# A change to a kernel

A Trainium2 kernel in raw Bass. Each change is traced through the code before it is run; then its result is given, and at the end why.

## The inputs

From the reference program:

~~~python
kernel_name = 'mk_seq_preln_d1_jaxref_r8_f91847'
_drawn_inputs = setup_inputs
def setup_inputs(seed: int=0):
    np.random.seed(seed)
    _w = jnp.asarray
    def _L0_attn_setup():
        import jax, jax.numpy as jnp
        import numpy as np
        H = 8
        LN_EPS = 1e-05
        key = jax.random.key(seed)
        ks = jax.random.split(key, 4)
        B, S, D = (4, 256, 128)
        x = jax.random.normal(ks[0], (B, S, D), dtype=jnp.float32)
        sc = 1.0 / np.sqrt(D)
        Wq = jax.random.normal(ks[1], (D, D), dtype=jnp.float32) * sc
        Wk = jax.random.normal(ks[2], (D, D), dtype=jnp.float32) * sc
        Wv = jax.random.normal(ks[3], (D, D * H), dtype=jnp.float32) * sc
        return {'x': x, 'Wq': Wq, 'bq': jnp.zeros((D,), jnp.float32), 'Wk': Wk, 'bk': jnp.zeros((D,), jnp.float32), 'Wv': Wv, 'bv': jnp.zeros((D * H,), jnp.float32), 'gamma': jnp.ones((D,), jnp.float32), 'beta': jnp.zeros((D,), jnp.float32)}
    _L0_attn_in = _L0_attn_setup()
    def _L0_ffn_setup():
        import jax, jax.numpy as jnp
        import numpy as np
        E = 8
        TOP_K = 2
        D = 128
        DFF = 4 * D
        key = jax.random.key(seed)
        ks = jax.random.split(key, 6)
        b, s = (4, 128)
        x = jax.random.normal(ks[0], (b, s, D), dtype=jnp.float32)
        centroids = jax.random.normal(ks[1], (E, D), dtype=jnp.float32)
        W1 = jax.random.normal(ks[2], (E, D, DFF), dtype=jnp.float32) * (1.0 / np.sqrt(D))
        b1 = jax.random.normal(ks[3], (E, DFF), dtype=jnp.float32) * 0.01
        W2 = jax.random.normal(ks[4], (E, DFF, D), dtype=jnp.float32) * (1.0 / np.sqrt(DFF))
        b2 = jax.random.normal(ks[5], (E, D), dtype=jnp.float32) * 0.01
        return {'x': x, 'centroids': centroids, 'W1': W1, 'b1': b1, 'W2': W2, 'b2': b2}
    _L0_ffn_in = _L0_ffn_setup()
    _d = {'L0_attn_x': _L0_attn_in['x'], 'L0_attn_Wq': _L0_attn_in['Wq'], 'L0_attn_bq': _L0_attn_in['bq'], 'L0_attn_Wk': _L0_attn_in['Wk'], 'L0_attn_bk': _L0_attn_in['bk'], 'L0_attn_Wv': _L0_attn_in['Wv'], 'L0_attn_bv': _L0_attn_in['bv'], 'L0_attn_gamma': _L0_attn_in['gamma'], 'L0_attn_beta': _L0_attn_in['beta'], 'L0_ffn_centroids': _L0_ffn_in['centroids'], 'L0_ffn_W1': _L0_ffn_in['W1'], 'L0_ffn_b1': _L0_ffn_in['b1'], 'L0_ffn_W2': _L0_ffn_in['W2'], 'L0_ffn_b2': _L0_ffn_in['b2']}
    _x0 = _d['L0_attn_x']
    _d['L0_attn_x'] = jax.random.normal(jax.random.fold_in(jax.random.key(seed), 1), (32, 256, 128), dtype=_x0.dtype)
    del _x0
    return _d
def setup_inputs(seed=0):
    import zlib
    import numpy as np
    out = dict(_drawn_inputs(seed))
    spreads = {'L0_attn_bq': (0.0, 0.1),
     'L0_attn_bk': (0.0, 0.8),
     'L0_attn_bv': (0.0, 0.1),
     'L0_attn_gamma': (1.0, 0.2),
     'L0_attn_beta': (0.0, 0.1)}
    factors = {'L0_ffn_b1': 8.0, 'L0_ffn_b2': 8.0}
    for name, (base, spread) in spreads.items():
        noise = np.random.default_rng([zlib.crc32(name.encode()), seed]).standard_normal(out[name].shape)
        drawn = base * np.exp(spread * noise) if base else spread * noise
        out[name] = jnp.asarray(drawn.astype(out[name].dtype))
    for name, factor in factors.items():
        out[name] = (out[name] * factor).astype(out[name].dtype)
    return out
~~~

## The kernel

This version passes the check below. Parts that the changes do not touch are left out, as marked.

~~~python
from contextlib import ExitStack
import concourse.bass as bass
from concourse import mybir
ALU = mybir.AluOpType
ACT = mybir.ActivationFunctionType
AX = mybir.AxisListType
F32 = mybir.dt.float32
F32R = mybir.dt.float32r
BF16 = mybir.dt.bfloat16
I32 = mybir.dt.int32
U32 = mybir.dt.uint32
P = 128
B, S, D = 32, 256, 128
H = 8
DK = D // H
EPS = 1e-5
TILES = B * S // P
PAIR = 2
RING = 4
M_ROW = 96
E = 8
DFF = 4 * D
FC = DFF // P
TOP_K = 2
SLOTS = 512
ROWS = B * S
REGION = ROWS + SLOTS
FFN_TILES = (ROWS * TOP_K + E * (SLOTS - 1)) // SLOTS
WIDTH = D + 2
def build(nc, x_in, Wq, bq, Wk, bk, Wv, bv, gamma, beta, cent, W1, b1, W2, b2, out):
    with ExitStack() as ctx:
        def sb(name, shape, dt=F32):
            return ctx.enter_context(nc.sbuf_tensor(name, shape, dt))
        def sem(name):
            return ctx.enter_context(nc.semaphore(name))
        X1 = sb("X1", [P, TILES, D])
        q_stack = [sb(f"q_stack{n}", [P, H, S], F32R) for n in range(RING)]
        k_stack = [sb(f"k_stack{n}", [P, H, S], F32R) for n in range(RING)]
        probs = [sb(f"probs{n}", [P, H, 2, S]) for n in range(2)]
        v_aug = [sb(f"v_aug{n}", [P, 4, H, 32]) for n in range(2)]
        q_hi = [sb(f"q_hi{n}", [P, 512], F32R) for n in range(2)]
        q_lo = [sb(f"q_lo{n}", [P, 512], F32R) for n in range(2)]
        k_hi = [sb(f"k_hi{n}", [P, 512], F32R) for n in range(2)]
        k_lo = [sb(f"k_lo{n}", [P, 512], F32R) for n in range(2)]
        xnT = [sb(f"xnT{n}", [P, 512]) for n in range(2)]
        z = sb("z", [P, 4, D])
        row_max = [sb(f"row_max{n}", [P, 2, H]) for n in range(2)]
        neg_maxT = [sb(f"neg_maxT{n}", [H, S], F32R) for n in range(2)]
        att = [sb(f"att{n}", [P, 2, 8, 32]) for n in range(2)]
        rden = [sb(f"rden{n}", [P, 2, 8]) for n in range(2)]
        att_n = [sb(f"att_n{n}", [P, 2, 8, DK]) for n in range(2)]
# ... lines 52 to 54 left out
        neg_mean = sb("neg_mean", [P, 4])
# ... lines 56 to 67 left out
        bv_s = sb("bv_s", [P, D])
        bq_c = sb("bq_c", [P, 1])
        bk_c = sb("bk_c", [P, 1])
        gamma_c = sb("gamma_c", [P, 1])
# ... lines 72 to 92 left out
        before = sb("before", [P, P], BF16)
# ... lines 94 to 119 left out
        pad_start = sb("pad_start", [P, E], I32)
        pad_rows = sb("pad_rows", [P, SLOTS // P, WIDTH])
        slots = nc.dram_tensor("slots", (E * REGION + SLOTS, WIDTH), F32).ap()
        b_all = sb("b_all", [P, E, FC + 1])
        b_cur = [sb(f"b_cur{n}", [P, FC + 1]) for n in range(4)]
        tick = [sb(f"tick{n}", [P, 1]) for n in range(2)]
        gate_row = [sb(f"gate_row{n}", [P, SLOTS // P, 2]) for n in range(4)]
        y_tile = [sb(f"y_tile{n}", [P, SLOTS // P, WIDTH]) for n in range(4)]
        ps_max = [ctx.enter_context(nc.psum_tensor(f"ps_max{n}", [P, 2, S], F32)) for n in range(2)]
        ps_st = [ctx.enter_context(nc.psum_tensor(f"ps_st{n}", [P, 2, S], F32)) for n in range(2)]
        ps_av = ctx.enter_context(nc.psum_tensor("ps_av", [P, 2, S], F32))
        ps_proj = ctx.enter_context(nc.psum_tensor("ps_proj", [P, 512], F32))
        ps_mv = ctx.enter_context(nc.psum_tensor("ps_mv", [P, 512], F32))
        ps_route = ctx.enter_context(nc.psum_tensor("ps_route", [P, 512], F32))
# ... lines 134 to 140 left out
        mv_ready = sem("mv_ready")
        var_ready = sem("var_ready")
        rstd_ready = sem("rstd_ready")
        shift_ready, shift2_ready = sem("shift_ready"), sem("shift2_ready")
        z_ready = sem("z_ready")
        zT_ready = sem("zT_ready")
        xnT_ready = sem("xnT_ready")
        q_proj, k_proj, v_proj = sem("q_proj"), sem("k_proj"), sem("v_proj")
        q_hi_ready, q_lo_ready = sem("q_hi_ready"), sem("q_lo_ready")
        k_hi_ready, k_lo_ready = sem("k_hi_ready"), sem("k_lo_ready")
        v_ready = sem("v_ready")
        stack_placed = [sem(f"stack_placed{n}") for n in range(RING)]
# ... lines 153 to 169 left out
        y_loaded = [sem(f"y_loaded{n}") for n in range(4)]
# ... lines 171 to 196 left out
        GATING = 13
        def wait(eng, s, value):
            if not isinstance(value, int) or value > 0:
                eng.wait_ge(s, value)
        class Period:
            def __init__(self, i, r):
                self.i, self.r, self.fixed = i, r, isinstance(i, int)
                self.odd = r % 2 == 1
            def batch(self, lag):
                o = self.r - lag
                b = self.i * 4 + o
                if self.fixed and not 0 <= b < B:
                    return None
                return b, self.i + o // 4, o % 4
            def pair(self, lead):
                o = self.r + lead
                assert o % 2 == 0
                n = self.i * 2 + o // 2
                if self.fixed and not 0 <= n < B // 2:
                    return None
                return n, (o // 2) % 2
        def same_parity(t, lead):
            return t.i + (t.r + lead) // 4
        def periods(eng, body):
            for j in range(-4, 12):
                body(Period(j // 4, j % 4))
            with eng.Fori(3, 7) as i:
                for r in range(4):
                    body(Period(i, r))
            for j in range(28, 40):
                body(Period(j // 4, j % 4))
        def cols(t, first, count):
            pattern = "p h t s -> p (h t s)" if len(t.shape) == 4 else "p h s -> p (h s)"
            return t[:].rearrange(pattern)[:, first * 512:(first + count) * 512]
        w1_raw = [cols(probs[0], n, 1) for n in range(2)]
        w2_raw = [cols(probs[0], 2 + n, 1) for n in range(2)]
        h_f32 = [cols(probs[1], n, 1) for n in range(2)]
        oT = [cols(probs[1], 2 + n, 1) for n in range(2)]
        res = [cols(probs[1], 4 + n, 1) for n in range(2)]
        w1_hi = [cols(q_stack[0], n, 1) for n in range(2)]
        w2_hi = [cols(q_stack[0], 2 + n, 1) for n in range(2)]
        w1_lo = [cols(q_stack[1], n, 1) for n in range(2)]
        w2_lo = [cols(q_stack[1], 2 + n, 1) for n in range(2)]
        y_hi = [cols(q_stack[2], n, 1) for n in range(2)]
        y_lo = [cols(q_stack[2], 2 + n, 1) for n in range(2)]
        h_hi = [[cols(k_stack[n], f, 1) for f in range(FC)] for n in range(2)]
        h_lo = [[cols(k_stack[2 + n], f, 1) for f in range(FC)] for n in range(2)]
        ps_h = [ps_st[n][:].rearrange("p a s -> p (a s)") for n in range(2)] + [ps_proj[:], ps_mv[:]]
        ps_o = [ps_max[n][:].rearrange("p a s -> p (a s)") for n in range(2)]
        ps_y = ps_av[:].rearrange("p a s -> p (a s)")
        ps_t = ps_route[:]
        class Step:
            def __init__(self, i, r):
                self.i, self.r, self.fixed = i, r, isinstance(i, int)
            def tile(self, lead):
                o = self.r + lead
                n = self.i * 4 + o
                if self.fixed and not 0 <= n < FFN_TILES:
                    return None
                return n, self.i + o // 4, o % 4
        def steps(eng, body):
            last = (FFN_TILES - 3) // 4
            for t in range(-2, 4):
                body(Step(t // 4, t % 4))
            with eng.Fori(1, last) as i:
                for r in range(4):
                    body(Step(i, r))
            for t in range(4 * last, FFN_TILES + 2):
                body(Step(t // 4, t % 4))
        def since(n, back):
            return not isinstance(n, int) or n >= back
        def loads(i, r, ring):
            return 16 * (i + 1) if ring == 4 else 16 * (i * 2 + r // 2 + 1)
        def tile_of(n, c):
            return X1[:, bass.ds(n * 4 + c, 1), :].rearrange("p o d -> p (o d)")
        def pad(eng, experts):
            for e in experts:
                start = eng.value_load(pad_start[0:1, e:e + 1], min_val=e * REGION, max_val=e * REGION + ROWS)
                eng.dma_start(slots[bass.ds(start, SLOTS), :].rearrange("(c p) w -> p c w", p=P),
                              pad_rows[:]).then_inc(padded, 16)
        block = ctx.enter_context(nc.Block())
        @block.sync
        def _(sp):
            xt = x_in.rearrange("b (c p) d -> p (b c) d", p=P)
            out_t = out.rearrange("b (c p) d -> p (b c) d", p=P)
            def load_x(n, par):
                sp.dma_start(X1[:, bass.ds(n * 4, 4), :], xt[:, bass.ds(n * 4, 4), :]).then_inc(x_loaded[par], 16)
            load_x(0, 0)
            sp.dma_start(cent_raw[:], cent).then_inc(cent_loaded, 16)
            sp.dma_start(gamma_c[:], gamma.rearrange("(p o) -> p o", o=1)).then_inc(norm_loaded, 16)
            sp.dma_start(beta_c[:], beta.rearrange("(p o) -> p o", o=1)).then_inc(norm_loaded, 16)
            sp.dma_start(Wq_raw[:], Wq).then_inc(qk_loaded, 16)
            sp.dma_start(bq_c[:], bq.rearrange("(h d o) -> d h o", h=H, o=1), allow_slow_non_contiguous=True).then_inc(qk_loaded, 16)
            sp.dma_start(Wk_raw[:], Wk).then_inc(qk_loaded, 16)
            sp.dma_start(bk_c[:], bk.rearrange("(h d o) -> d h o", h=H, o=1), allow_slow_non_contiguous=True).then_inc(qk_loaded, 16)
            load_x(1, 1)
            sp.dma_start(Wv_raw[:], Wv).then_inc(v_loaded, 16)
            sp.dma_start(bv_raw[:], bv.rearrange("(o n) -> o n", o=1).broadcast_to([P, D * H])).then_inc(v_loaded, 16)
            def body(t):
                if not t.odd:
                    p = t.pair(4)
                    if p and not (t.fixed and p[0] < 2):
                        wait(sp, bn_ready, 4 * (p[0] - 1))
                        load_x(*p)
                nb = t.batch(-1)
                if nb:
                    b, bi, slot = nb
                    n = bi * 2 + slot // 2
                    par = (slot // 2) % 2
                    wait(sp, q_lo_ready, n + 1)
                    wait(sp, k_lo_ready, n + 1)
                    if t.fixed and b < RING:
                        sp.wait_ge(q_rest_ready, b + 1)
                        sp.wait_ge(k_rest_ready, b + 1)
                    wait(sp, st_ready, 8 * b - 24)
                    half = slice((slot % 2) * S, (slot % 2) * S + S)
                    for part, (qs, ks) in enumerate(((q_hi, k_hi), (q_lo, k_hi), (q_hi, k_lo))):
                        for stack, src in ((q_stack, qs), (k_stack, ks)):
                            sp.dma_start(
                                stack[slot][part * DK:(part + 1) * DK, :, :].rearrange("p h s -> p (h s)").bitcast(F32),
                                src[par][:, half].bitcast(F32)).then_inc(stack_placed[slot], 16)
                nb = t.batch(4)
                if nb:
                    b = nb[0]
                    wait(sp, x1_ready, b + 1)
                    sp.dma_start(out_t[:, bass.ds(b * 2, 2), :], X1[:, bass.ds(b * 2, 2), :]).then_inc(x1_stored, 16)
            for f in range(FC):
                sp.dma_start(b_all[:, :, f:f + 1], b1.rearrange("e (f p o) -> f p e o", p=P, o=1)[f],
# ... lines 325 to 329 left out
            def load_w(n, i, r, w, dst, loaded, free):
                e = sp.value_load(table[0:1, bass.ds(n, 1), 1:2].rearrange("p a b -> p (a b)"), min_val=0, max_val=E - 1)
                if since(n, 2):
                    sp.wait_ge(free, n - 1)
                sp.dma_start(dst(r % 2), w[bass.ds(e, 1)].rearrange(
                    "e d f -> d (e f)" if w is W1 else "e (f p) d -> p (e f) d", p=P)).then_inc(loaded[r % 2], 16)
            def load_w1(n, i, r):
                load_w(n, i, r, W1, lambda par: w1_raw[par], w1_loaded, w1_lo_ready)
            def load_w2(n, i, r):
                load_w(n, i, r, W2, lambda par: w2_raw[par].rearrange("p (f d) -> p f d", f=FC), w2_loaded, w2_lo_ready)
# ... lines 340 to 342 left out
            load_w1(1, 0, 1)
            sp.dma_start(slots.rearrange("(c p) w -> p c w", p=P)[:, E * REGION // P:, :], pad_rows[:]).then_inc(padded, 16)
            def load(t):
                if t.tile(2):
                    n, i, r = t.tile(2)
                    row = sp.value_load(table[0:1, bass.ds(n, 1), 0:1].rearrange("p a b -> p (a b)"), min_val=0, max_val=E * REGION)
                    if not since(n, 1):
                        sp.wait_ge(padded, 16 * (E + 1))
                        for m in range(2):
                            for k in range(TOP_K):
                                sp.wait_ge(scattered[m][k], 64 * B // 4)
                    if since(n, 4):
                        sp.wait_ge(yT2_psum, n - 3)
                        sp.wait_ge(gate_row_ready, n - 3)
                    sp.dma_start(y_tile[r][:], slots[bass.ds(row, SLOTS), :].rearrange("(c p) w -> p c w", p=P)).then_inc(y_loaded[r], 16)
                    if since(n, 2):
                        load_w1(n, i, r)
                if t.tile(1) and since(t.tile(1)[0], 1):
                    load_w2(*t.tile(1))
            steps(sp, load)
        @block.gpsimd
        def _(pool):
# ... lines 365 to 369 left out
            def set_stack(n):
                pool.memset(k_stack[n][:].bitcast(F32), 1.0).then_inc(k_rest_ready, 1)
            def set_v_and_route():
                for n in range(2):
                    pool.memset(v_aug[n][:], 1.0).then_inc(v_rest_ready, 1)
                pool.iota(expert_i[:], pattern=[[1, E]], base=0, channel_multiplier=0).then_inc(iota_ready, 1)
                pool.iota(region_i[:], pattern=[[REGION, E]], base=0, channel_multiplier=0).then_inc(iota_ready, 1)
                pool.iota(token_i[:], pattern=[[P, 4]], base=0, channel_multiplier=1).then_inc(iota_ready, 1)
                pool.iota(tile_i[:], pattern=[[1, FFN_TILES]], base=0, channel_multiplier=0).then_inc(iota_ready, 1)
                pool.memset(ones_bf[:], 1.0).then_inc(route_const, 1)
                pool.memset(ones_e[:], 1.0).then_inc(route_const, 1)
                pool.memset(picked[:], 0.0).then_inc(route_const, 1)
                pool.memset(pad_rows[:], 0.0).then_inc(route_const, 1)
                pool.memset(tick[0][:], 0.0).then_inc(route_const, 1)
                pool.wait_ge(route_const, 5)
                pool.affine_select(out=before[:], in_=ones_bf[:], compare_op=ALU.is_gt, fill=0.0, base=0,
                                   pattern=[[1, P]], channel_multiplier=-1).then_inc(route_const, 1)
                pool.memset(pad_rows[:, :, D + 1].bitcast(I32), 2 * ROWS).then_inc(route_const, 1)
            def body(t):
                ln1 = None if t.odd else t.pair(4)
                ln2 = t.pair(-5) if t.odd else None
                if ln1:
                    wait(pool, var_ready, ln1[0] + 1)
                    wait(pool, z_ready, ln1[0])
                    pool.tensor_tensor(rstd[:], var_e[:], minus_half[:], ALU.pow).then_inc(rstd_ready, 1)
                    wait(pool, rstd_ready, ln1[0] + 1)
                    pool.tensor_tensor(shift[:], neg_mean[:], rstd[:], ALU.mult).then_inc(shift_ready, 1)
                if t.fixed and t.i == -1:
                    set_stack(t.r)
                    if t.r == RING - 1:
                        set_v_and_route()
                nb = t.batch(3)
                if nb:
                    b, bi, slot = nb
                    par = slot % 2
                    wait(pool, rden_ready, b + 1)
                    pool.tensor_tensor(att_n[par][:], att[par][:, :, :, 0:DK],
                                       rden[par][:].unsqueeze(3).to_broadcast([P, 2, 8, DK]),
                                       ALU.mult).then_inc(att_n_ready, 1)
                    wait(pool, att_n_ready, b + 1)
                    xs = X1[:, bass.ds(b * 2, 2), :]
                    pool.tensor_tensor(xs, xs, att_n[par][:].rearrange("p g m d -> p g (m d)"),
                                       ALU.add).then_inc(x1_ready, 1)
                if ln2:
                    wait(pool, var2_ready, ln2[0] + 1)
                    wait(pool, y_ready, ln2[0])
                    pool.tensor_tensor(rstd2[:], var2[:], minus_half[:], ALU.pow).then_inc(rstd2_ready, 1)
                    wait(pool, rstd2_ready, ln2[0] + 1)
                    pool.tensor_tensor(shift2[:], neg_mean2[:], rstd2[:], ALU.mult).then_inc(shift2_ready, 1)
                k, pr = (1, t.pair(-9)) if t.odd else (0, t.pair(-8))
                if pr and not t.odd:
                    wait(pool, slots_known, pr[0] + 1)
                    wait(pool, ticked, pr[0])
                    pool.tensor_tensor(tick[1][:], tick[0][:], tick[0][:], ALU.add).then_inc(ticked, 1)
                if pr:
                    n, par_s = pr
                    for c in range(4):
                        pool.indirect_dma_start(slots, bass.IndirectOffsetOnAxis(slot_idx[par_s][:, k, c:c + 1], 0),
                                                y_row[par_s][k][:, c, :], None).then_inc(scattered[par_s][k], 16)
            periods(pool, body)
# ... lines 430 to 433 left out
            def expert(t):
                if t.tile(1):
                    n, i, r = t.tile(1)
                    e = pool.value_load(table[0:1, bass.ds(n, 1), 1:2].rearrange("p a b -> p (a b)"), min_val=0, max_val=E - 1)
                    if since(n, 4):
                        pool.wait_ge(oT_ready, n - 3)
                    pool.wait_ge(b_loaded, 16 * (FC + 1))
                    pool.tensor_copy(b_cur[r][:], b_all[:, bass.ds(e, 1), :].rearrange("p a b -> p (a b)")).then_inc(b_ready, 1)
                if t.tile(0):
                    n, i, r = t.tile(0)
                    pool.wait_ge(w2_hi_ready, n + 1)
                    if since(n, 2):
                        pool.wait_ge(o_psum, n - 1)
                    pool.tensor_tensor(w2_lo[r % 2], w2_raw[r % 2], w2_hi[r % 2].bitcast(F32), ALU.subtract).then_inc(w2_lo_ready, 1)
                if t.tile(-2):
                    n, i, r = t.tile(-2)
# ... lines 450 to 455 left out
                    pool.wait_ge(ticked, B // 2 + n)
                    pool.tensor_tensor(tick[1][:], tick[0][:], tick[0][:], ALU.add).then_inc(ticked, 1)
                    for c in range(SLOTS // P):
                        pool.indirect_dma_start(
                            out_rows, bass.IndirectOffsetOnAxis(gate_row[r][:, c, 1:2].bitcast(I32), 0),
                            res[par][:, c * P:(c + 1) * P], None, bounds_check=last_row, oob_is_err=False,
                            compute_op=ALU.add).then_inc(added[par], 16)
            steps(pool, expert)
            pool.wait_ge(added[0], 64 * ((FFN_TILES + 1) // 2))
            pool.wait_ge(added[1], 64 * (FFN_TILES // 2))
        @block.scalar
        def _(act):
# ... lines 468 to 475 left out
            def exps(t, h):
                nb = t.batch(2)
                if nb:
                    b, bi, slot = nb
                    if h == 0:
                        wait(act, av_done, 2 * b - 2)
                    wait(act, st_ready, 8 * b + h + 1)
                    act.activation(probs[slot % 2][:, h, :, :], ps_st[h % 2][:], ACT.Exp,
                                   scale=DK ** -0.5).then_inc(exp_done, 1)
            def body(t):
# ... lines 486 to 489 left out
                for h in range(H):
                    exps(t, h)
                    if h in (0, 1) and prep:
                        n = prep[0]
                        if h == 0:
                            wait(act, shift_ready, n + 1)
                            wait(act, zT_ready, n)
                        for c in range(2 * h, 2 * h + 2):
# ... lines 498 to 501 left out
                    if h in (1, 2) and ry:
                        ny, py = ry
                        if h == 1:
                            wait(act, shift2_ready, ny + 1)
                            if not (t.fixed and ny < 2):
                                act.wait_ge(scattered[py][0], 64 * same_parity(t, -6))
# ... lines 508 to 517 left out
                    if h == 1 and t.batch(1):
                        b, bi, slot = t.batch(1)
                        wait(act, maxT_ready, b + 1)
                        if not (t.fixed and b < 2):
                            o = slot - 2
                            act.wait_ge(m_placed[o % 4], 16 * (bi + o // 4 + 1))
# ... lines 524 to 527 left out
                        act.wait_ge(stack_placed[slot], 96 * (bi + 1))
                        act.dma_start(q_stack[slot][M_ROW:M_ROW + 1, :, :].rearrange("p h s -> p (h s)").bitcast(F32),
                                      neg_maxT[slot % 2][:].bitcast(F32)).then_inc(m_placed[slot], 16)
                    if h == 1 and prep_k:
                        n, par = prep_k
                        wait(act, k_proj, n + 1)
                        act.activation(k_hi[par][:], ps_proj[:], ACT.Identity, bias=bk_c[:, 0:1]).then_inc(k_hi_ready, 1)
                    if h == 3 and prep:
                        n, par = prep
                        wait(act, zT_ready, n + 1)
                        wait(act, v_proj, n - 1)
                        act.activation(xnT[par][:], ps_proj[:], ACT.Identity, bias=beta_c[:, 0:1],
                                       scale=gamma_c[:, 0:1]).then_inc(xnT_ready, 1)
                    if h == 5 and prep:
                        n, par = prep
                        wait(act, q_proj, n + 1)
                        if not (t.fixed and n < 2):
                            for o in (t.r + 3 - 4, t.r + 3 - 3):
                                act.wait_ge(stack_placed[o % 4], 96 * (t.i + o // 4 + 1))
                        act.activation(q_hi[par][:], ps_proj[:], ACT.Identity, bias=bq_c[:, 0:1]).then_inc(q_hi_ready, 1)
                    if h == 6 and ry:
                        ny, py = ry
                        wait(act, yT_psum, ny + 1)
                        act.activation(yT[:], ps_route[:], ACT.Copy).then_inc(yT_ready, 1)
                    if h == 7 and ry:
                        wait(act, y_ready, ny + 1)
                        if not (t.fixed and ny < 2):
                            act.wait_ge(scattered[py][1], 64 * same_parity(t, -6))
                        act.activation(y_row[py][1][:, :, 0:D], y_row[py][0][:, :, 0:D], ACT.Copy).then_inc(y_copied, 1)
# ... lines 557 to 560 left out
            def hidden(t, f):
                if t.tile(0):
                    n, i, r = t.tile(0)
# ... lines 564 to 566 left out
                    act.wait_ge(h_psum, 4 * n + f + 1)
                    if not (t.fixed and 4 * n + f < 2):
                        act.wait_ge(h_lo_ready, 4 * n + f - 1)
                    act.activation(h_f32[f % 2], ps_h[f], ACT.Gelu, bias=b_cur[r][:, f:f + 1]).then_inc(h_f32_ready, 1)
                    if f == 0 and since(n, 2):
                        act.wait_ge(o_psum, n - 1)
                    act.activation(h_hi[par][f], ps_h[f], ACT.Gelu, bias=b_cur[r][:, f:f + 1]).then_inc(h_hi_ready, 1)
            def body_b(t):
                hidden(t, 0)
                if t.tile(1):
                    n, i, r = t.tile(1)
                    act.wait_ge(yT2_psum, n + 1)
                    act.activation(y_hi[r % 2], ps_y, ACT.Copy).then_inc(y_hi_ready, 1)
                hidden(t, 1)
                hidden(t, 2)
                hidden(t, 3)
            steps(act, body_b)
        @block.tensor
        def _(pe):
# ... lines 586 to 601 left out
            def st_unit(t, h):
                nb = t.batch(2)
                if nb:
                    b, bi, slot = nb
                    if h == 0:
                        pe.wait_ge(m_placed[slot], 16 * (bi + 1))
                    wait(pe, exp_done, 8 * b + h - 1)
                    for tc in range(2):
                        last = pe.matmul(ps_st[h % 2][:, tc, :], k_stack[slot][:, h, tc * P:(tc + 1) * P],
                                         q_stack[slot][:, h, :], start=True, stop=True)
                    last.then_inc(st_ready, 1)
# ... lines 613 to 631 left out
            def body(t):
                prep = t.pair(3) if t.odd else None
                prep_k = None if t.odd else t.pair(2)
                prep_v = None if t.odd else t.pair(0)
                rank_n = None if t.odd else t.pair(-8)
                route = None if t.odd else t.pair(-6)
                logits_n = t.pair(-7) if t.odd else None
                for k in range(8):
                    max_unit(t, k)
                    if k == 1 and t.batch(1):
                        b, bi, slot = t.batch(1)
                        wait(pe, smax_reduced, 8 * b + 8)
                        wait(pe, neg_maxT_ready, b)
                        if t.odd and t.pair(-1):
                            wait(pe, v_ready, t.pair(-1)[0] + 1)
                        for sc in range(2):
                            last = pe.transpose(ps_mv[0:H, sc * P:(sc + 1) * P], row_max[slot % 2][:, sc, :], ident[:])
                        last.then_inc(maxT_ready, 1)
                    if k == 1 and prep_k:
                        n, par = prep_k
                        wait(pe, q_hi_ready, n + 1)
                        wait(pe, q_lo_ready, n + 1)
                        pe.matmul(ps_proj[:], Wk_p[:], xnT[par][:], start=True, stop=True).then_inc(k_proj, 1)
                    if k == 2 and rank_n:
                        if t.fixed and rank_n[0] == 0:
                            pe.wait_ge(route_const, 7)
                        wait(pe, picked_ready, rank_n[0] + 1)
                        rank = ps_route[:, 0:5 * E]
# ... lines 660 to 663 left out
                                             start=False, stop=(c == 3))
                        last.then_inc(rank_ready, 1)
                    if k == 3 and prep:
                        n, par = prep
                        wait(pe, z_ready, n + 1)
                        wait(pe, k_hi_ready, n)
                        wait(pe, k_lo_ready, n)
                        for c in range(4):
                            last = pe.transpose(ps_proj[:, c * P:(c + 1) * P], z[:, c, :], ident[:])
                        last.then_inc(zT_ready, 1)
                    if k == 5 and prep:
                        n, par = prep
                        if t.fixed and n == 0:
                            pe.wait_ge(qk_ready, 2)
                        wait(pe, xnT_ready, n + 1)
                        pe.matmul(ps_proj[:], Wq_p[:], xnT[par][:], start=True, stop=True).then_inc(q_proj, 1)
                    if k == 6 and route:
                        ny, py = route
# ... lines 682 to 712 left out
            def three(o, w_hi, w_lo, x_hi, x_lo, start, stop):
                pe.matmul(o, w_hi, x_hi, start=start, stop=False)
                pe.matmul(o, w_lo, x_hi, start=False, stop=False)
                return pe.matmul(o, w_hi, x_lo, start=False, stop=stop)
            def body_b(t):
                for f in range(FC):
                    part = slice(f * P, (f + 1) * P)
                    if t.tile(0):
                        n, i, r = t.tile(0)
# ... lines 722 to 730 left out
                    if t.tile(-1):
                        n, i, r = t.tile(-1)
# ... lines 733 to 743 left out
                    if f == 1 and t.tile(-2):
                        n, i, r = t.tile(-2)
# ... lines 746 to 751 left out
                    if f == 0 and t.tile(1):
                        n, i, r = t.tile(1)
                        pe.wait_ge(y_loaded[r], loads(i, r, 4))
                        if since(n, 1):
                            pe.wait_ge(y_lo_ready, n)
                        for c in range(SLOTS // P):
                            last = pe.transpose(ps_y[:, c * P:(c + 1) * P], y_tile[r][:, c, 0:D], ident[:])
                        last.then_inc(yT2_psum, 1)
            steps(pe, body_b)
        @block.vector
        def _(dve):
            dve.memset(q_stack[0][:].bitcast(F32), 0.0).then_inc(q_rest_ready, 1)
            def set_up(r):
                for n in (1, 2) if r == 1 else (3,):
                    dve.memset(q_stack[n][:].bitcast(F32), 0.0).then_inc(q_rest_ready, 1)
                if r == 3:
                    dve.wait_ge(v_loaded, 2 * 16)
                    dve.tensor_reduce(Wv_s[:], Wv_raw[:].rearrange("p (n g) -> p n g", g=8), AX.X, ALU.add).then_inc(wv_ready, 1)
                    dve.tensor_reduce(bv_s[:], bv_raw[:].rearrange("p (n g) -> p n g", g=8), AX.X, ALU.add).then_inc(wv_ready, 1)
            def reduce_unit(t, k):
                nb = t.batch(0)
                if nb:
                    b, bi, slot = nb
                    if k == 0:
                        wait(dve, maxT_ready, b - 1)
                    sc, hp = k // 4, k % 4
                    wait(dve, smax_ready, 8 * b + k + 1)
                    dve.tensor_reduce(row_max[slot % 2][:, sc, 2 * hp:2 * hp + 2], ps_max[k % 2][:], AX.X,
                                      ALU.max).then_inc(smax_reduced, 1)
            def split(n, par, src_ready, hi, lo, lo_ready, hi_ready, bias):
                wait(dve, hi_ready, n + 1)
                dve.scalar_tensor_tensor(out=lo[par][:], in0=ps_proj[:], scalar=bias[:, 0:1], in1=hi[par][:].bitcast(F32),
                                         op0=ALU.add, op1=ALU.subtract).then_inc(lo_ready, 1)
            def own(n, count):
                wait(dve, gating, GATING * n + count)
            def step(ins):
                ins.then_inc(gating, 1)
            def over_e(a):
                return a[:].unsqueeze(2).to_broadcast([P, 4, E])
            def choose(k, n, par):
                if k == 2:
                    wait(dve, expn_ready, n + 1)
                    step(dve.tensor_scalar(den[:], expn[:], 1.0, None, ALU.add))
                if k == 3:
                    own(n, 1)
# ... lines 797 to 814 left out
            def place(k, n, par, t):
                rank = ps_route[:, 0:5 * E].rearrange("p (c e) -> p c e", e=E)
                if k == 0:
                    own(n, 6)
                    wait(dve, rank_ready, n)
                    dve.tensor_tensor(picked[:, 0:4, :], chosen[0][:], chosen[1][:], ALU.add).then_inc(picked_ready, 1)
                    step(dve.tensor_tensor(gate_sum[:], top[:, :, 0], top[:, :, 1], ALU.add))
                if k == 2:
                    own(n, 7)
                    step(dve.reciprocal(gate_rcp[:], gate_sum[:]))
                if k == 3:
# ... lines 826 to 828 left out
                    own(n, 9)
                    dve.tensor_tensor(fill[:], rank[:, 4, :], fill[:], ALU.add).then_inc(filled, 1)
                if k == 4:
                    wait(dve, y_copied, n + 1)
# ... lines 833 to 836 left out
                if k == 5:
                    own(n, 10)
                    step(dve.tensor_scalar(token[:], token[:], float(4 * P), None, ALU.add))
                    for c in range(TOP_K):
                        last = dve.tensor_tensor(slot_sel[c][:], slot_all[:], chosen[c][:], ALU.mult)
                    step(last)
                if k == 6:
                    own(n, 12)
                    for c in range(TOP_K):
                        last = dve.tensor_reduce(slot_f[:, c, :], slot_sel[c][:], AX.X, ALU.add)
                    step(last)
                if k == 7:
                    own(n, 13)
                    if not (t.fixed and n < 2):
                        for c in range(TOP_K):
                            dve.wait_ge(scattered[par][c], 64 * same_parity(t, -8))
                    dve.tensor_copy(slot_idx[par][:], slot_f[:]).then_inc(slots_known, 1)
            def body(t):
                ln1 = None if t.odd else t.pair(4)
                ln2 = t.pair(-5) if t.odd else None
                prep_q = t.pair(3) if t.odd else None
                prep_k = None if t.odd else t.pair(2)
                prep_v = None if t.odd else t.pair(0)
                chn = t.pair(-7) if t.odd else None
                pln = None if t.odd else t.pair(-8)
                for k in range(8):
                    if k == 1 and ln1:
                        wait(dve, bn_ready, 4 * ln1[0] + 4)
# ... lines 865 to 870 left out
                    reduce_unit(t, k)
                    if k == 2 and t.fixed and t.i == -1 and t.odd:
                        set_up(t.r)
                    if k == 2 and t.fixed and t.i == t.r == 0:
                        dve.wait_ge(iota_ready, 4)
                        for dst, src in ((expert_n, expert_i), (region, region_i), (fill, region_i), (token, token_i), (tile_n, tile_i)):
                            dve.tensor_copy(dst[:], src[:]).then_inc(floats_ready, 1)
                    if k == 5 and t.fixed and t.i == t.r == 0:
                        dve.wait_ge(floats_ready, 5)
                    if k == 3 and prep_k:
                        n, par = prep_k
                        split(n, par, k_proj, k_hi, k_lo, k_lo_ready, k_hi_ready, bk_c)
                    if k == 4 and t.batch(3):
                        b, bi, slot = t.batch(3)
                        par = slot % 2
                        wait(dve, av_done, 2 * b + 2)
                        wait(dve, x1_ready, b - 1)
                        dve.transpose(att[par][:].rearrange("p g m d -> p (g m) d"),
# ... lines 889 to 897 left out
                    if k == 1 and ln1:
                        n, par = ln1
                        for c in range(4):
                            last = dve.bn_aggr(mv[:, c, :], bn[:, c, :])
                        last.then_inc(mv_ready, 1)
                        wait(dve, mv_ready, n + 1)
                        dve.tensor_scalar(neg_mean[:], mv[:, :, 0], -1.0, None, ALU.mult)
                        dve.tensor_scalar(var_e[:], mv[:, :, 1], 1.0 + EPS, EPS * EPS, ALU.mult, ALU.add).then_inc(var_ready, 1)
                    if k == 2 and ln2:
                        n = ln2[0]
                        wait(dve, x1_ready, 2 * n + 2)
                        for c in range(4):
                            dve.bn_stats(bn2[:, c, :], tile_of(n, c)).then_inc(bn2_ready, 1)
                    if k == 5 and ln2:
                        n = ln2[0]
                        for c in range(4):
                            last = dve.bn_aggr(mv2[:, c, :], bn2[:, c, :])
                        last.then_inc(mv2_ready, 1)
                        wait(dve, mv2_ready, n + 1)
                        dve.tensor_scalar(neg_mean2[:], mv2[:, :, 0], -1.0, None, ALU.mult)
                        dve.tensor_scalar(var2[:], mv2[:, :, 1], EPS, None, ALU.add).then_inc(var2_ready, 1)
                    if k == 7 and prep_q:
                        n, par = prep_q
                        split(n, par, q_proj, q_hi, q_lo, q_lo_ready, q_hi_ready, bq_c)
                    if k == 6 and prep_v:
                        n, par = prep_v
                        wait(dve, v_proj, n + 1)
                        wait(dve, av_done, 4 * n - 4)
                        dve.tensor_tensor(v_aug[par][:, :, :, 0:DK],
                                          ps_mv[:].rearrange("p (c h d) -> p c h d", c=4, h=H),
                                          bv_s[:].rearrange("p (o h d) -> p o h d", o=1, h=H).to_broadcast([P, 4, H, DK]),
                                          ALU.add).then_inc(v_ready, 1)
                    if chn:
                        choose(k, *chn)
# ... lines 932 to 935 left out
            def make(ins):
                made[0] += 1
                ins.then_inc(tabling, 1)
                dve.wait_ge(tabling, made[0])
            def over_tiles(a):
                return a[:].unsqueeze(1).to_broadcast([P, FFN_TILES, E])
            dve.wait_ge(filled, B // 2)
            make(dve.tensor_tensor(total[:], fill[:], region[:], ALU.subtract))
            make(dve.tensor_scalar(tiles_i[:, 0, :], total[:], float(SLOTS - 1), None, ALU.add))
            make(dve.tensor_scalar(tiles_i[:, 1, :], tiles_i[:, 0, :], SLOTS.bit_length() - 1, None, ALU.arith_shift_right))
            make(dve.tensor_copy(tiles_f[:], tiles_i[:, 1, :]))
# ... lines 947 to 959 left out
            dve.wait_ge(table_ready, 1)
            def lo_part(lo, x, hi, s):
                dve.tensor_tensor(lo, x, hi.bitcast(F32), ALU.subtract).then_inc(s, 1)
            def hi_part(hi, x, loaded, value, s):
                dve.wait_ge(loaded, value)
                dve.tensor_copy(hi, x).then_inc(s, 1)
            def hidden_lo(t, f):
                if t.tile(0):
                    n, i, r = t.tile(0)
                    dve.wait_ge(h_hi_ready, 4 * n + f + 1)
                    lo_part(h_lo[r % 2][f], h_f32[f % 2], h_hi[r % 2][f], h_lo_ready)
            def body_b(t):
                if t.tile(-2):
                    n, i, r = t.tile(-2)
                    dve.wait_ge(o_psum, n + 1)
                    if since(n, 2):
                        dve.wait_ge(o_tok_psum, n - 1)
                    dve.tensor_scalar(oT[r % 2], ps_o[r % 2], b_cur[r][:, FC:FC + 1], None, ALU.add).then_inc(oT_ready, 1)
                if t.tile(1):
                    n, i, r = t.tile(1)
                    hi_part(w1_hi[r % 2], w1_raw[r % 2], w1_loaded[r % 2], loads(i, r, 2), w1_hi_ready)
                hidden_lo(t, 0)
                if t.tile(1):
                    n, i, r = t.tile(1)
                    dve.wait_ge(y_hi_ready, n + 1)
                    lo_part(y_lo[r % 2], ps_y, y_hi[r % 2], y_lo_ready)
                if t.tile(0):
                    n, i, r = t.tile(0)
                    hi_part(w2_hi[r % 2], w2_raw[r % 2], w2_loaded[r % 2], loads(i, r, 2), w2_hi_ready)
                hidden_lo(t, 1)
                if t.tile(1):
                    n, i, r = t.tile(1)
                    dve.wait_ge(w1_hi_ready, n + 1)
                    lo_part(w1_lo[r % 2], w1_raw[r % 2], w1_hi[r % 2], w1_lo_ready)
                if t.tile(-2):
                    n, i, r = t.tile(-2)
# ... lines 996 to 1003 left out
                if t.tile(-1):
                    n, i, r = t.tile(-1)
                    if since(n, 4):
                        dve.wait_ge(added[r % 2], 64 * (i * 2 + r // 2 - 1))
                    dve.wait_ge(y_loaded[r], loads(i, r, 4))
                    dve.tensor_copy(gate_row[r][:, :, 0], y_tile[r][:, :, D])
                    dve.tensor_copy(gate_row[r][:, :, 1].bitcast(I32), y_tile[r][:, :, D + 1].bitcast(I32)).then_inc(gate_row_ready, 1)
                hidden_lo(t, 3)
            steps(dve, body_b)
_INS = ['L0_attn_x', 'L0_attn_Wq', 'L0_attn_bq', 'L0_attn_Wk', 'L0_attn_bk', 'L0_attn_Wv', 'L0_attn_bv', 'L0_attn_gamma', 'L0_attn_beta',
        'L0_ffn_centroids', 'L0_ffn_W1', 'L0_ffn_b1', 'L0_ffn_W2', 'L0_ffn_b2']
def kernel(**inputs):
# ... lines 1016 to 1021 left out
    for name in _INS:
        a = _np.ascontiguousarray(inputs[name])
        arrays[f"in_{name}_dram"] = a
        args.append(nc.dram_tensor(f"in_{name}_dram", a.shape, _mybir.dt.from_np(a.dtype), kind="ExternalInput").ap())
    args.append(nc.dram_tensor("out_0_dram", (B, S, D), F32, kind="ExternalOutput").ap())
# ... lines 1027 to 1030 left out
~~~

## The check

Each version is built for the chip and then run in the instruction-level simulator with its race detector on. The run must end, and the outputs must be finite and agree with the reference within bounds. A version can fail by a data race, a semaphore race, a deadlock, NaN or inf, wrong values, a read of memory that it has not written, or a refusal by the build. The simulator fills memory that was never written with NaN and refuses most reads of bytes that still belong to an earlier tile.

## Change 1, to the kernel above

~~~diff
--- before.py
+++ after.py
@@ -42,6 +42,8 @@
         q_lo = [sb(f"q_lo{n}", [P, 512], F32R) for n in range(2)]
         k_hi = [sb(f"k_hi{n}", [P, 512], F32R) for n in range(2)]
         k_lo = [sb(f"k_lo{n}", [P, 512], F32R) for n in range(2)]
+        q_f32 = sb("q_f32", [P, 512])
+        k_f32 = sb("k_f32", [P, 512])
         xnT = [sb(f"xnT{n}", [P, 512]) for n in range(2)]
         z = sb("z", [P, 4, D])
         row_max = [sb(f"row_max{n}", [P, 2, H]) for n in range(2)]
@@ -124,7 +126,6 @@
         b_cur = [sb(f"b_cur{n}", [P, FC + 1]) for n in range(4)]
         tick = [sb(f"tick{n}", [P, 1]) for n in range(2)]
         gate_row = [sb(f"gate_row{n}", [P, SLOTS // P, 2]) for n in range(4)]
-        y_tile = [sb(f"y_tile{n}", [P, SLOTS // P, WIDTH]) for n in range(4)]
         ps_max = [ctx.enter_context(nc.psum_tensor(f"ps_max{n}", [P, 2, S], F32)) for n in range(2)]
         ps_st = [ctx.enter_context(nc.psum_tensor(f"ps_st{n}", [P, 2, S], F32)) for n in range(2)]
         ps_av = ctx.enter_context(nc.psum_tensor("ps_av", [P, 2, S], F32))
@@ -233,6 +234,9 @@
         h_f32 = [cols(probs[1], n, 1) for n in range(2)]
         oT = [cols(probs[1], 2 + n, 1) for n in range(2)]
         res = [cols(probs[1], 4 + n, 1) for n in range(2)]
+        rows = SLOTS // P * WIDTH
+        y_tile = [probs[b][:].rearrange("p h t s -> p (h t s)")[:, c:c + rows].rearrange("p (c w) -> p c w", w=WIDTH)
+                  for b, c in ((0, 4 * 512), (0, 4 * 512 + rows), (0, 4 * 512 + 2 * rows), (1, 6 * 512))]
         w1_hi = [cols(q_stack[0], n, 1) for n in range(2)]
         w2_hi = [cols(q_stack[0], 2 + n, 1) for n in range(2)]
         w1_lo = [cols(q_stack[1], n, 1) for n in range(2)]
@@ -354,7 +358,7 @@
                     if since(n, 4):
                         sp.wait_ge(yT2_psum, n - 3)
                         sp.wait_ge(gate_row_ready, n - 3)
-                    sp.dma_start(y_tile[r][:], slots[bass.ds(row, SLOTS), :].rearrange("(c p) w -> p c w", p=P)).then_inc(y_loaded[r], 16)
+                    sp.dma_start(y_tile[r], slots[bass.ds(row, SLOTS), :].rearrange("(c p) w -> p c w", p=P)).then_inc(y_loaded[r], 16)
                     if since(n, 2):
                         load_w1(n, i, r)
                 if t.tile(1) and since(t.tile(1)[0], 1):
@@ -385,6 +389,9 @@
                 pool.affine_select(out=before[:], in_=ones_bf[:], compare_op=ALU.is_gt, fill=0.0, base=0,
                                    pattern=[[1, P]], channel_multiplier=-1).then_inc(route_const, 1)
                 pool.memset(pad_rows[:, :, D + 1].bitcast(I32), 2 * ROWS).then_inc(route_const, 1)
+            def lo_part(n, par, x, hi, lo, hi_ready, lo_ready):
+                wait(pool, hi_ready, n + 1)
+                pool.tensor_tensor(lo[par][:], x[:], hi[par][:].bitcast(F32), ALU.subtract).then_inc(lo_ready, 1)
             def body(t):
                 ln1 = None if t.odd else t.pair(4)
                 ln2 = t.pair(-5) if t.odd else None
@@ -398,6 +405,9 @@
                     set_stack(t.r)
                     if t.r == RING - 1:
                         set_v_and_route()
+                if not t.odd and t.pair(2):
+                    n, par = t.pair(2)
+                    lo_part(n, par, k_f32, k_hi, k_lo, k_hi_ready, k_lo_ready)
                 nb = t.batch(3)
                 if nb:
                     b, bi, slot = nb
@@ -410,6 +420,9 @@
                     xs = X1[:, bass.ds(b * 2, 2), :]
                     pool.tensor_tensor(xs, xs, att_n[par][:].rearrange("p g m d -> p g (m d)"),
                                        ALU.add).then_inc(x1_ready, 1)
+                if t.odd and t.pair(3):
+                    n, par = t.pair(3)
+                    lo_part(n, par, q_f32, q_hi, q_lo, q_hi_ready, q_lo_ready)
                 if ln2:
                     wait(pool, var2_ready, ln2[0] + 1)
                     wait(pool, y_ready, ln2[0])
@@ -531,6 +544,8 @@
                     if h == 1 and prep_k:
                         n, par = prep_k
                         wait(act, k_proj, n + 1)
+                        wait(act, k_lo_ready, n)
+                        act.activation(k_f32[:], ps_proj[:], ACT.Identity, bias=bk_c[:, 0:1])
                         act.activation(k_hi[par][:], ps_proj[:], ACT.Identity, bias=bk_c[:, 0:1]).then_inc(k_hi_ready, 1)
                     if h == 3 and prep:
                         n, par = prep
@@ -544,6 +559,8 @@
                         if not (t.fixed and n < 2):
                             for o in (t.r + 3 - 4, t.r + 3 - 3):
                                 act.wait_ge(stack_placed[o % 4], 96 * (t.i + o // 4 + 1))
+                        wait(act, q_lo_ready, n)
+                        act.activation(q_f32[:], ps_proj[:], ACT.Identity, bias=bq_c[:, 0:1])
                         act.activation(q_hi[par][:], ps_proj[:], ACT.Identity, bias=bq_c[:, 0:1]).then_inc(q_hi_ready, 1)
                     if h == 6 and ry:
                         ny, py = ry
@@ -650,7 +667,6 @@
                     if k == 1 and prep_k:
                         n, par = prep_k
                         wait(pe, q_hi_ready, n + 1)
-                        wait(pe, q_lo_ready, n + 1)
                         pe.matmul(ps_proj[:], Wk_p[:], xnT[par][:], start=True, stop=True).then_inc(k_proj, 1)
                     if k == 2 and rank_n:
                         if t.fixed and rank_n[0] == 0:
@@ -667,7 +683,6 @@
                         n, par = prep
                         wait(pe, z_ready, n + 1)
                         wait(pe, k_hi_ready, n)
-                        wait(pe, k_lo_ready, n)
                         for c in range(4):
                             last = pe.transpose(ps_proj[:, c * P:(c + 1) * P], z[:, c, :], ident[:])
                         last.then_inc(zT_ready, 1)
@@ -778,10 +793,6 @@
                     wait(dve, smax_ready, 8 * b + k + 1)
                     dve.tensor_reduce(row_max[slot % 2][:, sc, 2 * hp:2 * hp + 2], ps_max[k % 2][:], AX.X,
                                       ALU.max).then_inc(smax_reduced, 1)
-            def split(n, par, src_ready, hi, lo, lo_ready, hi_ready, bias):
-                wait(dve, hi_ready, n + 1)
-                dve.scalar_tensor_tensor(out=lo[par][:], in0=ps_proj[:], scalar=bias[:, 0:1], in1=hi[par][:].bitcast(F32),
-                                         op0=ALU.add, op1=ALU.subtract).then_inc(lo_ready, 1)
             def own(n, count):
                 wait(dve, gating, GATING * n + count)
             def step(ins):
@@ -854,8 +865,6 @@
             def body(t):
                 ln1 = None if t.odd else t.pair(4)
                 ln2 = t.pair(-5) if t.odd else None
-                prep_q = t.pair(3) if t.odd else None
-                prep_k = None if t.odd else t.pair(2)
                 prep_v = None if t.odd else t.pair(0)
                 chn = t.pair(-7) if t.odd else None
                 pln = None if t.odd else t.pair(-8)
@@ -877,9 +886,6 @@
                             dve.tensor_copy(dst[:], src[:]).then_inc(floats_ready, 1)
                     if k == 5 and t.fixed and t.i == t.r == 0:
                         dve.wait_ge(floats_ready, 5)
-                    if k == 3 and prep_k:
-                        n, par = prep_k
-                        split(n, par, k_proj, k_hi, k_lo, k_lo_ready, k_hi_ready, bk_c)
                     if k == 4 and t.batch(3):
                         b, bi, slot = t.batch(3)
                         par = slot % 2
@@ -916,9 +922,6 @@
                         wait(dve, mv2_ready, n + 1)
                         dve.tensor_scalar(neg_mean2[:], mv2[:, :, 0], -1.0, None, ALU.mult)
                         dve.tensor_scalar(var2[:], mv2[:, :, 1], EPS, None, ALU.add).then_inc(var2_ready, 1)
-                    if k == 7 and prep_q:
-                        n, par = prep_q
-                        split(n, par, q_proj, q_hi, q_lo, q_lo_ready, q_hi_ready, bq_c)
                     if k == 6 and prep_v:
                         n, par = prep_v
                         wait(dve, v_proj, n + 1)
~~~

### Trace

**Step 1. Hunks in order.**
- New SBUF buffers `q_f32` and `k_f32`, each [P, 512] F32.
- The four `y_tile` buffers are dropped and redefined as views of `probs[0]` and `probs[1]`.
- SP loads into `y_tile[r]`, now an AP.
- Pool gains `lo_part`: k at even periods before the batch(3) work, q at odd periods after it. It touches `k_lo`, `q_lo` and their semaphores.
- ACT waits `k_lo_ready`/`q_lo_ready` at n and writes `k_f32`/`q_f32` ahead of `k_hi`/`q_hi`.
- PE drops its waits on `q_lo_ready` and `k_lo_ready`.
- DVE loses `split` and both calls, with their waits on `q_hi_ready` and `k_hi_ready`.

**Step 2. Space and views.** Growth is 2 x 2048 = 4096 bytes; 4 x 520 x 4 = 8320 bytes are freed. `probs` holds 8*2*256 = 4096 elements per partition. With `rows` = 520, the views of `probs[0]` cover 2048..2567, 2568..3087 and 3088..3607. `w1_raw` and `w2_raw` end at 2047. The view of `probs[1]` covers 3072..3591; `res` ends at 3071. There is no overlap, and everything fits.

**Step 3. Can a y load meet attention's use of `probs`?** Before tile 0, SP waits for `padded` and for all `scattered[m][k]` at 64*B//4 = 512. The last scatter follows the last `x1_ready`, which follows `rden_ready` and `av_done`, so the probability reads have finished. Tiles 1 onward are issued behind that wait. Reuse at n >= 4 keeps `yT2_psum` and `gate_row_ready` at n-3. `y_tile[r][:, c, 0:D]` and the I32 bitcast index a view with unit last step and equal element size. The aliasing is ordered.

**Step 4. New operands.** Pool reads `x`, which is SBUF, and `hi`, also SBUF, and writes SBUF. No PSUM reaches Pool. ACT reads PSUM `ps_proj`. The subtraction is (proj+bias) - hi, as before, with `q_f32` carrying the unrounded value. Legal, and the same arithmetic.

**Step 5. Is `q_f32` complete when Pool reads it?** Its activation has no increment; the next one, `q_hi`, has `q_hi_ready`. Both are ACT datapath instructions, and the Trainium skill's PSUM page calls the ScalarE queue strict FIFO, with engine-attached increments firing on completion. The increment of the later activation therefore stands for both. For n=0, Pool waits for 1; for n=1, for 2. Before overwriting, ACT waits `q_lo_ready` >= n, so Pool's read of n-1 is over. `k_f32` has the same pair of waits.

**Step 6. Reuse of `q_lo[par]`/`k_lo[par]` and of `ps_proj`.** ACT waits `stack_placed` for batches 2n-4 and 2n-3 before `q_hi`. Pool's `q_lo` write follows `q_hi_ready`. `k_proj` follows `q_hi_ready`, so `k_lo` is covered too. `ps_proj` is no longer read by DVE; its readers are the two activations, and `q_hi_ready` n+1 precedes the k matmul while `k_hi_ready` n precedes the next transpose. The removed PE waits are not needed for this bank.

**Step 7. Deadlock?** Number periods T. Pool at T=8 waits for k pair 5, produced by ACT at h=1 of T=8, which needs PE k=1 of T=8 and DVE reductions. DVE at T=8, k=4 needs `x1_ready` >= b-1 = 4, batches 0..3, whereas Pool handled batch 4 at T=7. At T=9 Pool first handles batch 6, then waits for `q_hi` at h=5. ACT at T=9, h=0 needs `shift_ready` for pair 6, given by Pool at the start of T=8. `shift2` for pair 2, made after the q wait at T=9, is used by ACT at T=10. Pool's T=-3 does `set_stack(1)` and then waits for q pair 0, whose shift was made at T=-4. No cycle appears.

**Step 8. Which orders did the removed DVE waits carry?** DVE writes `neg_mean` and `var_e` for pair n at T=2n-4, k=1:
`dve.tensor_scalar(neg_mean[:], mv[:, :, 0], -1.0, None, ALU.mult)`.
Pool's pow reads `var_e`, and after it the multiply reads `neg_mean`: `pool.tensor_tensor(shift[:], neg_mean[:], rstd[:], ALU.mult).then_inc(shift_ready, 1)`.
Both buffers are single. Before pair n+1 is written, DVE must know `shift_ready` >= n+1.
Previously the q `split` at T=2n-3, k=7 waited `q_hi_ready` n+1. That follows `q_proj`, `xnT_ready`, `zT_ready`, `z_ready` and ACT's wait on `shift_ready` n+1. This chain is gone.

**Step 9. Is another chain left in a middle trip?** Pair 6 is written at T=8, pair 7 at T=10. PE at T=9, k=3 waits `z_ready` >= 7. DVE's reductions k=4..7 at T=9 wait on `smax_ready`, and PE's later max units come behind that wait. DVE thus learns of pair 6's shift before T=10. The last, pair 15 at T=26, has batch 25 at T=25 in the same way. For pair 2 at T=0, `reduce_unit(0)` at T=0 follows PE's T=-1 wait `z_ready` >= 2, and the write comes after it. These trips are ordered.

**Step 10. The first trips.** Pair 0 is written at T=-4, pair 1 at T=-2. `batch(0)` is None for T<0, so no `smax_ready` wait exists. At T=-3 DVE performs `set_up(1)`, two memsets without waits. The split for pair 0, with `q_hi_ready` >= 1, stood here and is removed. At T=-2, k=1 the printed waits are `bn_ready` >= 8 and `mv_ready` >= 2. The latter is DVE's own, and the printed increments of `bn_ready` are not visible. x for pair 1 comes from `load_x(1, 1)`, issued without a wait on Pool. The place and choose blocks do not exist yet.
So the write of `neg_mean` and `var_e` for pair 1 has no printed order after Pool's pow and multiply for pair 0. Pool's side gives none either: it waits for `var_ready` >= 1 and for its own `rstd_ready` >= 1. A slow Pool could read pair 1's variance or mean.

**Step 11. What is unseen.** Lines 865 to 870, in DVE's body beside the `bn_ready` wait, are left out and could hold a wait on `shift_ready`; they are not guessed at. The sister buffers `neg_mean2`/`var2` have no explicit wait in print. Their order comes from `expn_ready` in `choose` (T=2n+5, k=2 waits for pair n-1, before the k=5 write), which the change keeps.

**Step 12. Other lost orders.** `v_aug` keeps `av_done`, `row_max` keeps `maxT_ready`, `att` keeps `x1_ready`, and `slot_idx` keeps `scattered`. SP keeps `q_rest_ready` and `k_rest_ready` for the first four batches. None of these used the removed waits.

**Step 13. Weighing.** Aliasing, space, the new Pool subtraction and progress all hold. The one open place is the write-after-read on `neg_mean` and `var_e` between pairs 0 and 1, ordered before only through the removed `q_hi_ready` wait. On the printed lines the forecast is a data race there, early in the run, tempered by the six unseen lines.

Verdict before the run: it fails with a data race (chance of passing: 42 in 100).

### Result

The version failed with a data race.

~~~text
RaceCondition: Single-core race (core 0)
WRITE(neg_mean) without proper synchronization with prior op READ(neg_mean) which is Pool instruction #10, but this WRITE is only synchronized with Pool instructions through #4.
Prior Instruction I-1082 :  PL TensorTensor wait:S[rstd_ready]>=1 out=[dt.float32@shift_set:[[4, 128], [1, 4]]] in=[dt.float32@neg_mean_set:[[4, 128], [1, 4]], dt.float32@rstd_set:[[4, 128], [1, 4]]] op=AluOpType.mult  update:S[shift_ready]++1
Current Instruction I-6065 : DVE TensorScalarPtr wait:S[mv_ready]>=2 out=[dt.float32@neg_mean_set:[[4, 128], [1, 4]]] in=[dt.float32@mv_set:[[8, 128], [2, 4]], -1] op0=AluOpType.mult reverse0=False op1=AluOpType.bypass reverse1=False apply_transpose=False is_tensor_scalar_addr=False is_scalar_tensor_tensor=False is_tensor_tensor_scan=False negate_second_output=False 
~~~

## Trying a fix

Step 10 found this fault: the WRITE is DVE's second `neg_mean`, its own wait `mv_ready` >= 2; the READ is Pool #10, pair 0's multiply, known only through #4. DVE must wait for `shift_ready` >= n, which also protects `var_e`, read before that multiply.

~~~diff
--- before.py
+++ after.py
@@ -904,4 +904,5 @@
                     if k == 1 and ln1:
                         n, par = ln1
+                        wait(dve, shift_ready, n)
                         for c in range(4):
                             last = dve.bn_aggr(mv[:, c, :], bn[:, c, :])
~~~

Pool increments `shift_ready` once per pair, after its `rstd_ready` wait, so count n ends every read of pair n-1; pair 0 skips the wait. The awaited multiply stands two periods earlier in Pool, before work that needs the new statistics, so no cycle is expected. `neg_mean2` and `var2` keep their order through `expn_ready`. The remaining risk is another order that the removed waits carried in lines left out. Chance of passing: 85 in 100.

The patched version passed the check.

The run confirms the wait on `shift_ready` and, with it, the rest of the change in the simulator; the patched version was not run on a chip. It cures the fault and keeps the whole change. The wait stands ahead of `bn_aggr`, so it also puts that write of `mv` after Pool's previous multiply, which does not read `mv`. The forecast's order for `neg_mean2` and `var2` through `expn_ready` rests partly on left-out lines.

## Why change 1 failed

The rule that decides the case is that when two engines touch the same bytes and at least one of them writes, a semaphore wait, a chain of such waits, or a draining barrier of both engines must order the two accesses; the Trainium skill's page "Trainium Architecture — The Big Picture" calls unsynced concurrent access to the same memory a real hazard.

Before the change, `wait(dve, hi_ready, n + 1)` in `split` for q pair 0 put DVE's writes of `neg_mean` and `var_e` for pair 1 after Pool's reads for pair 0, because ACT waits for `shift_ready` before it writes `q_hi`. It stood one period before those writes.

A chip could compute pair 0's shift with pair 1's mean if Pool lags (not run).

The trace in hindsight. The forecast was right, and by the true cause. Steps 8 and 10 decided it, and both hold.

Steps 7 and 9 rest partly on left-out lines (`max_unit`, the increment of `z_ready`), as does step 11's `expn_ready` chain. The result settles step 11's doubt: lines 865 to 870 hold no wait that orders Pool's read. The patched version adds no wait for `neg_mean2` and `var2` and passes, which agrees with the order that step 11 gives them. It also keeps the aliased `y_tile` and Pool's `lo_part`, and the check finds no fault in them. Step 6 is wrong to name only two activations as readers of `ps_proj`: ACT's `xnT` activation reads it too. PE's wait on `xnT_ready` ahead of the q matmul covers that read, so the step's conclusion stands.

To carry over. When work moves from one engine to another and its waits go with it, list what else those waits ordered, on the old engine and on engines that wait for it. Test each such access in the first and last trips as well as the middle ones, since the steady-state waits may be missing there.
